# A change to a kernel

A Trainium2 kernel in raw Bass. Each change is traced through the code before it is run; then its result is given, and at the end why.

## The inputs

The reference program's inputs, by name, type and shape:

~~~text
x: float32 [2500, 512]
src: int32 [40000]
dst: int32 [40000]
L0_gnn_W: float32 [512, 512]
L0_gnn_b_w: float32 [512]
L0_gnn_a: float32 [1024]
L0_gnn_b_a: float32 []
L0_ffn_Wg: float32 [512, 8]
L0_ffn_bg: float32 [8]
L0_ffn_W1: float32 [8, 512, 256]
L0_ffn_b1: float32 [8, 256]
L0_ffn_W2: float32 [8, 256, 512]
L0_ffn_b2: float32 [8, 512]
~~~

## The kernel

This version passes the check below. Parts that the changes do not touch are left out, as marked.

~~~python
from contextlib import ExitStack
import concourse.bass as bass
from concourse import mybir
P = 128
F32 = mybir.dt.float32
F32R = mybir.dt.float32r
BF16 = mybir.dt.bfloat16
I32 = mybir.dt.int32
I16 = mybir.dt.int16
ALU = mybir.AluOpType
ACT = mybir.ActivationFunctionType
AX = mybir.AxisListType
# ... lines 13 to 15 left out
def gnn_moe_kernel(nc, x, src, dst, gnn_W, gnn_b_w, gnn_a, gnn_b_a, Wg, bg, W1, b1, W2, b2, out):
    N, D = x.shape
    E = src.shape[0]
    KT = D // P
    NT = -(-N // P)
# ... lines 21 to 30 left out
    HALF = HD + 1
    ROW = 2 * HALF + 2
    ONE, S_SRC = HD, 2 * HALF - 1
    NX, F = W1.shape[0], W1.shape[2]
    HF = F // P
# ... lines 36 to 41 stand in the diff
    with ExitStack() as ctx:
        def sb(name, shape, dt):
            return ctx.enter_context(nc.sbuf_tensor(name, shape, dt))
        def sem(name):
            return ctx.enter_context(nc.semaphore(name))
        rden = sb("rden", [P, NT], F32)
        ident = sb("ident", [P, P], F32)
        stats = sb("stats", [P, 2, 2, 6], F32)
# ... lines 50 to 55 stand in the diff
        top = [0]
        def size(shape, dt):
            n = 1
            for k in shape[1:]:
                n *= k
            return -(-n * (2 if dt in (BF16, I16) else 4) // 32) * 32
        def sg(name, shape, dt, into=None):
            top[0] += size(shape, dt)
            return (into or ctx).enter_context(nc.sbuf_tensor(name, shape, dt))
# ... lines 65 to 71 left out
        xn = sg("xn", [P, 2, 2, D], F32, early)
# ... lines 73 to 103 left out
        wa = sg("wa", [P, KT], F32, early)
        wa_hl = sg("wa_hl", [P, 2, KT], F32R, early)
        wa_rep = sg("wa_rep", [P, 2, KT, P], F32R, early)
        region3 = region2 + max(top[0] - region2, NX * (KT * F + HF * D) * 4)
        early.close()
        top[0] = 0
        W1_hi = sg("W1_hi", [P, NX, KT, F], F32R)
# ... lines 111 to 113 left out
        hot_t = sg("hot_t", [P, ITEMS, TILES], BF16, hot)
        hot_v = sg("hot_v", [P, 2, ITEMS, TILES], BF16, hot)
# ... lines 116 to 118 left out
        xg = sg("xg", [P, YR, D], F32)
        gi = sg("gi", [P, YR, 1], I32)
        si = sg("si", [P, YR, 1], I32)
        xgT = sg("xgT", [P, 2, 2, KT * P], F32R)
# ... lines 123 to 125 left out
        expert_of = sg("expert_of", [1, TILES + 4], I32)
        src_row = sg("src_row", [P, TILES], I32)
        dst_row = sg("dst_row", [P, TILES], I32)
        share = sg("share", [P, TILES], F32)
        b1_b = sg("b1_b", [P, NX, F], F32)
        b2_b = sg("b2_b", [P, NX, D], F32)
        W2_hi = sg("W2_hi", [P, NX, HF, D], F32R)
        routing = ctx.enter_context(ExitStack())
        before_routing = top[0]
# ... lines 135 to 141 stand in the diff
        part_i = sr("part_i", [P, 1], I32)
        part1 = sr("part1", [P, 1], F32)
        beyond = sr("beyond", [P, TILES], F32)
        beyond_i = sr("beyond_i", [P, TILES], I32)
        valid = sr("valid", [P, 2, NT], F32)
        below = sr("below", [P, P], F32)
        all_1 = sr("all_1", [P, P], F32)
        prob = sr("prob", [P, 2, NT], F32)
        score = sr("score", [P, NT, NX], F32)
        pr = sr("pr", [P, NT, NX], F32)
        pick = sr("pick", [P, NT, NX], F32)
        red = sr("red", [P, NT], F32)
        choice = sr("choice", [P, NX, 2, NT], F32)
        rank = sr("rank", [P, NX, ITEMS], F32)
        zeros = sr("zeros", [P, NX * ITEMS], F32)
        per = sr("per", [P, 8, NX], F32)
        per_i = sr("per_i", [P, NX], I32)
        pos = sr("pos", [P, ITEMS], F32)
        pos_i = sr("pos_i", [P, 3, ITEMS], I32)
        pos_f = sr("pos_f", [P, 2, ITEMS], F32)
        prob_b = sr("prob_b", [P, 3, ITEMS], BF16)
        prob_r = sr("prob_r", [P, 2, ITEMS], F32)
        inv = sr("inv", [P, 3, TILES], F32)
        ends = sr("ends", [1, TILES, NX], F32)
# ... lines 166 to 172 stand in the diff
        assert top[0] <= region2
        routing.close()
        top[0] = before_routing
        hidT = sg("hidT", [P, 2, 2, HF * P], F32R)
        y_b = sg("y_b", [P, 2, D], F32)
        y = sg("y", [P, YR, D], F32)
        reach("gap2", region2)
        whole = ctx.enter_context(ExitStack())
        W1_e = sg("W1_e", [P, NX, KT, F], F32, whole)
        W2_e = sg("W2_e", [P, NX, HF, D], F32, whole)
        assert top[0] <= region3
        whole.close()
        W1_lo = sg("W1_lo", [P, NX, KT, F], F32R)
        W2_lo = sg("W2_lo", [P, NX, HF, D], F32R)
        pair = [ctx.enter_context(nc.psum_tensor(f"ps{i}", [P, 2, 512], F32)) for i in range(4)]
        ps = [pair[i // 2][:, i % 2, :] for i in range(8)]
# ... lines 189 to 194 stand in the diff
            return ap.rearrange("p (a d) -> p a d", a=2)
        def features(t):
            return acc[:, bass.ds(t, 1), :, 0:HD].rearrange("p t a d -> p (t a) d")
        ld_x = [[sem(f"ld_x{s}{j}") for j in range(2)] for s in range(2)]
        ld_W, ld_edge, ld_par = sem("ld_W"), sem("ld_edge"), sem("ld_par")
        pads, ident_ok, ids_ok, zeros_ok = sem("pads"), sem("ident_ok"), sem("ids_ok"), sem("zeros_ok")
        dv = sem("dv_setup")
        W_hi, W_ok, wa_ok, edges_f, edges_ps, edges_ok = (sem(n) for n in (
            "W_hi", "W_ok", "wa_ok", "edges_f", "edges_ps", "edges_ok"))
        mm_ps, win_ok, mm_ok = sem("mm_ps"), sem("win_ok"), sem("mm_ok")
        stats_ok, std_ok, rstd_ok, xn_ok = (sem(n) for n in ("stats_ok", "std_ok", "rstd_ok", "xn_ok"))
        xT_ps, xT_hi, xT_lo = sem("xT_ps"), sem("xT_hi"), sem("xT_lo")
        h_ps, row_ok, d_ps, d_ok = (sem(n) for n in ("h_ps", "row_ok", "d_ps", "d_ok"))
        dot_ok, s_ok = sem("dot_ok"), sem("s_ok")
        st_row = [[sem(f"st_row{s}{j}") for j in range(2)] for s in range(2)]
        idx_ok = sem("idx_ok")
        got = [sem(f"got{r}") for r in range(RING)]
        exp_ok = sem("exp_ok")
        max_ok = [sem("max_ok0"), sem("max_ok1")]
        S_ok, agg_ok = sem("S_ok"), sem("agg_ok")
        xexp_ok, xmax_ok, xS_ok, xagg_ok = (sem(n) for n in ("xexp_ok", "xmax_ok", "xS_ok", "xagg_ok"))
# ... lines 216 to 225 stand in the diff
        st_x1 = sem("st_x1")
        W1_hi_ok, W2_hi_ok, W1_lo_ok, W2_lo_ok = (sem(n) for n in ("W1_hi_ok", "W2_hi_ok", "W1_lo_ok", "W2_lo_ok"))
        gi_ok, si_ok = sem("gi_ok"), sem("si_ok")
        got_x = [sem(f"got_x{r}") for r in range(YR)]
        put_y = sem("put_y")
        x_ps, x_hi, x_lo, hid_ps, hid_ok, gelu_ok, hidT_ps, hidT_hi, hidT_lo, y_ps, yb_ok, y_ok = (sem(n) for n in (
            "x_ps", "x_hi", "x_lo", "hid_ps", "hid_ok", "gelu_ok", "hidT_ps", "hidT_hi", "hidT_lo", "y_ps", "yb_ok",
            "y_ok"))
        st_out = sem("st_out")
        def experts(eng, regs, i):
            eng.load(regs, expert_of[0:1, bass.ds(i, len(regs))])
# ... lines 237 to 242 stand in the diff
                    experts(eng, regs[0:n + 1], i)
                for k in range(n):
                    step(at + k, i + k, regs[k + 1] if regs else None, regs[k] if regs else None)
            some(0, 4, 0)
            some(4, 4, 4)
            with eng.Fori(2, TILES // 4) as b:
                some(4 * b, 4, 4)
            for i in range(TILES // 4 * 4, TILES + 2):
                some(i, 1, i)
        def parts_of(i):
            return i < TILES, 1 <= i <= TILES, i >= 2
        def window_words(eng, regs, i, back=0):
            eng.load(regs, window[0:1, bass.ds(RING * i + BACK - back, len(regs))])
        def field(word, shift, mask, most):
            return nc.s_assert_within((word >> shift) & mask if shift else word & mask, 0, most,
# ... lines 258 to 268 left out
        def _(sp):
            def load_x(u, s, j):
                if u is not None:
                    tile = x[0:(NT - 1) * P, :].rearrange("(t p) d -> t p d", p=P)[bass.ds(2 * u + j, 1)]
# ... lines 273 to 297 left out
            sp.dma_start(bw_b[:, :], gnn_b_w.partition_broadcast(P)).then_inc(ld_par, 16)
            sp.dma_start(a_b[:, :, :].rearrange("p a d -> p (a d)"), gnn_a.partition_broadcast(P)).then_inc(ld_par, 16)
            sp.dma_start(ba_b[:, :], gnn_b_a.partition_broadcast(P)).then_inc(ld_par, 16)
            def step(u, s, i, ahead):
                if ahead:
                    for j in range(2):
                        sp.wait_ge(xn_ok, 2 * u + j + 1)
                        load_x(*((u + 2, s, j) if ahead == 1 or j == 0 else (None, s, j)))
                store_rows(u, s, i)
# ... lines 307 to 311 left out
            step(8, 0, 4, 0)
            step(9, 1, 4, 0)
# ... lines 314 to 318 left out
            with sp.Fori(0, NX) as e:
                sp.wait_ge(agg_ok, NG // (NX + 1) * e + 1)
                sp.dma_start(W1_e[:, bass.ds(e, 1), :, :].rearrange("p e k f -> p (e k) f"),
                             W1.rearrange("e (k p) f -> p e k f", p=P)[:, bass.ds(e, 1)]
                             .rearrange("p e k f -> p (e k) f")).then_inc(ld_W1, 16)
                sp.dma_start(W2_e[:, bass.ds(e, 1), :, :].rearrange("p e k d -> p (e k) d"),
                             W2.rearrange("e (k p) d -> p e k d", p=P)[:, bass.ds(e, 1)]
                             .rearrange("p e k d -> p (e k) d")).then_inc(ld_W2, 16)
            def load_x2(u, s, j, last=False):
                if last:
                    sp.dma_start(x_in[0:LAST, s, j, :], x[(NT - 1) * P:N, :]).then_inc(ld_x2[s][j], 16)
                else:
                    tile = x[0:(NT - 1) * P, :].rearrange("(t p) d -> t p d", p=P)[bass.ds(2 * u + j, 1)]
                    sp.dma_start(x_in[:, s, j, :], tile.rearrange("t p d -> (t p) d")).then_inc(ld_x2[s][j], 16)
            def store_xn(u, s):
                for j in range(2):
                    sp.wait_ge(xn2_ok, 2 * u + j + 1)
                    sp.dma_start(xn_table[bass.ds((2 * u + j) * P, P), :], xn[:, s, j, :]).then_inc(st_xn[s][j], 16)
            def store_x1(t):
                sp.dma_start(result[bass.ds(t * P, P), :].rearrange("p (a d) -> p a d", a=2), features(t))\
# ... lines 339 to 342 left out
                    load_x2(u + 2, s, j, last and j == 1)
                    store_x1(2 * u + j)
                store_xn(u, s)
            for u in range(2):
                for j in range(2):
# ... lines 348 to 358 stand in the diff
            x_step(NT // 2 - 4, 0)
            x_step(NT // 2 - 3, 1, last=True)
            for s in range(2):
                u = NT // 2 - 2 + s
                for j in range(2):
# ... lines 364 to 369 stand in the diff
            sp.wait_ge(st_out, 32)
        @block.gpsimd
        def _(pool):
            nc.gpsimd.memset(edge_i[:, 0, :, :], 0)
            nc.gpsimd.memset(edge_i[:, 1, :, :], 4095).then_inc(pads, 1)
            nc.gpsimd.memset(ident[:, :], 0.0).then_inc(zeros_ok, 1)
            pool.wait_ge(zeros_ok, 1)
            nc.gpsimd.affine_select(out=ident[:, :], in_=ident[:, :], compare_op=ALU.not_equal, fill=1.0, base=0,
# ... lines 378 to 382 left out
            def copy_idx(g, r):
                nc.gpsimd.tensor_copy(idx[:, r, :], srcT[:, bass.ds(GC * g, GC)]).then_inc(idx_ok, 1)
            def gather(g, r, last=False):
                pool.wait_ge(idx_ok, g + 1)
                if not (isinstance(g, int) and g < RING):
# ... lines 388 to 390 left out
                for c in range(GC):
                    nc.gpsimd.indirect_dma_start(
                        out=rows[:, r, c, :], out_offset=None, in_=table,
                        in_offset=bass.IndirectOffsetOnAxis(ap=idx[:, r, c:c + 1], axis=0)).then_inc(got[r], 16)
# ... lines 395 to 403 left out
            with pool.Fori(1, NG // RING - 1) as i:
# ... lines 405 to 411 left out
            nc.gpsimd.iota(beyond_i[:, :], pattern=[[0, TILES]], base=NTN, channel_multiplier=1)
# ... lines 413 to 423 left out
            for e in range(NX):
                pool.wait_ge(W2_hi_ok, e + 1)
                nc.gpsimd.tensor_tensor(W2_lo[:, e, :, :], W2_e[:, e, :, :], W2_hi[:, e, :, :].bitcast(F32),
                                        ALU.subtract).then_inc(W2_lo_ok, 1)
            pool.wait_ge(W1_hi_ok, 1)
            nc.gpsimd.tensor_tensor(W1_lo[:, :, :, :], W1_e[:, :, :, :], W1_hi[:, :, :, :].bitcast(F32),
                                    ALU.subtract).then_inc(W1_lo_ok, 1)
            def copy_gi(i, r):
# ... lines 432 to 461 stand in the diff
                for j in range(2):
                    pool.wait_ge(st_xn[s][j], 16 * NT // 4)
            pool.wait_ge(st_x1, 16 * (NT + 1))
# ... lines 465 to 476 stand in the diff
            pe.wait_ge(ident_ok, 1)
            def edge_columns(k):
                for j in range(CJ):
                    m = pe.transpose(ps_edge[:, j * P:(j + 1) * P], edge_f[:, k, j, :], ident[:, :])
                m.then_inc(edges_ps, 1)
            def transposes(u, s):
                for j in range(2):
                    pe.wait_ge(xn_ok, 2 * u + j + 1)
                    for k in range(KT):
                        m = pe.transpose(psT[s][k // 2][:, (k % 2) * 2 * P + j * P:(k % 2) * 2 * P + (j + 1) * P],
                                         xn[:, s, j, k * P:(k + 1) * P], ident[:, :])
                m.then_inc(xT_ps, 1)
            def products(u, s, first):
                pe.wait_ge(xT_lo, u + 1)
                three = [(0, 0), (1, 0), (0, 1)]
                for j in range(2):
                    if not first:
                        pe.wait_ge(row_ok, 2 * u + j - 1)
                    n = 0
                    for k in range(KT):
                        for a, b in three:
                            m = pe.matmul(ps_h[j][:, :], xT[:, s, a, k, j * P:(j + 1) * P], Wb[:, b, k, :],
                                          start=(n == 0), stop=(n == 3 * KT - 1))
                            n += 1
                    m.then_inc(h_ps, 1)
                if first:
# ... lines 503 to 506 left out
                for k in range(KT):
                    for a, b in three:
                        m = pe.matmul(ps_d[:, 0:2 * P], wa_rep[:, b, k, :], xT[:, s, a, k, :],
                                      start=(n == 0), stop=(n == 3 * KT - 1))
# ... lines 511 to 541 left out
            def group(g, r, i):
                pe.wait_ge(S_ok, g + 1)
                if not (isinstance(g, int) and g < 2):
# ... lines 545 to 548 left out
                with pe.If(extra > 0):
                    before = pe.snap(before_in(word))
                    with pe.Fori(0, extra) as n:
# ... lines 552 to 561 left out
            with pe.Fori(1, NG // RING) as i:
# ... lines 563 to 565 left out
            def normal_T(u, s):
                for j in range(2):
                    pe.wait_ge(xn2_ok, 2 * u + j + 1)
                    if j == 0 and not (isinstance(u, int) and u < 2):
                        pe.wait_ge(xnT_ok, u - 1)
                    for k in range(KT):
                        m = pe.transpose(psT[s][j][:, k * P:(k + 1) * P], xn[:, s, j, k * P:(k + 1) * P], ident[:, :])
# ... lines 573 to 597 stand in the diff
            pe.matmul(ps_sum[:, NX:2 * NX], all_1[:, :], per[:, 0, :], start=True, stop=True).then_inc(cnt_ps, 1)
            pe.wait_ge(hot_ok, 1)
            for v in range(2):
                for t in range(ITEMS):
                    m = pe.matmul(ps_inv[:, v * TILES:(v + 1) * TILES], hot_r[:, t, :], hot_v[:, v, t, :],
# ... lines 603 to 605 left out
            for t in range(ITEMS):
                for v in range(3):
                    m = pe.matmul(ps_share[:, 0:TILES], hot_r[:, t, :], hot_p[:, v, t, :],
                                  start=(t == 0 and v == 0), stop=(t == ITEMS - 1 and v == 2))
            m.then_inc(inv_ps, 1)
            def tile_step(i, n, e_mid, e_old):
                s, r, peeled = i % 2, i % YR, isinstance(n, int)
                new, mid, old = parts_of(i) if peeled else (True, True, True)
                three = [(0, 0), (1, 0), (0, 1)]
                if old:
                    pe.wait_ge(gelu_ok, n - 1)
                    if not (peeled and n < 3):
                        pe.wait_ge(hidT_lo, n - 2)
                    for k in range(HF):
                        m = pe.transpose(ps_hT[:, k * P:(k + 1) * P], act_h[:, s, k * P:(k + 1) * P], ident[:, :])
                    m.then_inc(hidT_ps, 1)
                if new:
                    pe.wait_ge(got_x[r], tile_count(n, i))
                    if not (peeled and n < 1):
                        pe.wait_ge(x_lo, n)
                    for k in range(KT):
                        m = pe.transpose(ps_x[:, k * P:(k + 1) * P], xg[:, r, k * P:(k + 1) * P], ident[:, :])
                    m.then_inc(x_ps, 1)
                if mid:
                    e = expert_in(pe, e_mid)
                    pe.wait_ge(x_lo, n)
                    if not (peeled and n < 3):
# ... lines 633 to 639 left out
                if old:
                    e = expert_in(pe, e_old)
                    pe.wait_ge(hidT_lo, n - 1)
                    if not (peeled and n < 4):
                        pe.wait_ge(yb_ok, n - 3)
# ... lines 645 to 658 left out
        def _(act):
            regs = [act.alloc_register(f"act_window{k}") for k in range(RING + 1)]
            def std_of(u, s):
                act.wait_ge(stats_ok, u + 1)
                nc.scalar.activation(std[:, s, :], mv[:, s, :, 1], ACT.Sqrt, bias=eps[:, :]).then_inc(std_ok, 1)
# ... lines 664 to 671 left out
            def s_dst(u):
                act.wait_ge(d_ps, u + 1)
                nc.scalar.activation(sdst_b[:, bass.ds(2 * P * u, 2 * P)], ps_d[:, 0:2 * P], ACT.Copy).then_inc(d_ok, 1)
            std_of(0, 0)
            act.wait_ge(ld_W, 16)
            nc.scalar.activation(Wb[:, 0, :, :], Wf[:, :, :], ACT.Copy).then_inc(W_hi, 1)
            high_xT(0, 0)
            std_of(1, 1)
            def step(u, s, i, ahead):
                if ahead:
                    high_xT(u + 1, 1 - s)
                    if ahead > 1:
                        std_of(u + 2, s)
                s_dst(u)
            step(0, 0, 0, 2)
            with act.Fori(0, NT // 4 - 2) as i:
                step(2 * i + 1, 1, i, 2)
                step(2 * i + 2, 0, i + 1, 2)
            step(NT // 2 - 3, 1, NT // 4 - 2, 2)
            step(NT // 2 - 2, 0, NT // 4 - 1, 1)
            step(NT // 2 - 1, 1, NT // 4 - 1, 0)
            def weights(q, r, tile):
                for k, (e, scale) in enumerate(((E1, 1.0), (E2, SLOPE))):
                    for c in range(GC):
                        bias = rows[:, r, c, S_SRC + k:S_SRC + k + 1]
                        m = nc.scalar.activation(e[:, q, c, :], sdst_b[:, bass.ds(tile * P, P)], ACT.Exp,
                                                 bias=bias, scale=scale)
                return m
            def extras(r):
                word = act.snap(regs[r])
                extra = act.snap(extra_in(word))
                with act.If(extra > 0):
                    tile, before = act.snap(tile_in(word)), act.snap(before_in(word))
                    with act.Fori(0, extra) as n:
# ... lines 706 to 717 left out
            with act.Fori(0, NG // RING) as i:
                window_words(act, regs, i, 1)
                for r in range(RING):
                    group(r, i)
            extras(RING)
# ... lines 723 to 763 stand in the diff
                    if not (peeled and n < 4):
                        act.wait_ge(y_ps, n - 3)
                    nc.scalar.activation(hidT[:, s, 0, :], ps_hT[:, 0:F], ACT.Copy).then_inc(hidT_hi, 1)
                if new:
                    act.wait_ge(x_ps, n + 1)
                    if not (peeled and n < 2):
                        act.wait_ge(hid_ps, n - 1)
                    nc.scalar.activation(xgT[:, s, 0, :], ps_x[:, :], ACT.Copy).then_inc(x_hi, 1)
                if mid:
                    act.wait_ge(hid_ok, n)
# ... lines 774 to 788 stand in the diff
        @block.vector
        def _(dve):
            regs = [dve.alloc_register(f"dve_window{k}") for k in range(RING + BACK)]
            n_dv = [0]
            def link(ins):
                n_dv[0] += 1
                ins.then_inc(dv, 1)
                dve.wait_ge(dv, n_dv[0])
# ... lines 797 to 800 left out
            def normal(u, s):
                for j in range(2):
                    dve.wait_ge(ld_x[s][j], 16 * (u // 2 + 1) if isinstance(u, int) else u * 8 + 16 - 8 * s)
# ... lines 804 to 806 left out
                for j in range(2):
                    m = nc.vector.bn_aggr(mv[:, s, j, :], stats[:, s, j, :])
                m.then_inc(stats_ok, 1)
                dve.wait_ge(std_ok, u + 1)
                nc.vector.reciprocal(rstd[:, s, :], std[:, s, :]).then_inc(rstd_ok, 1)
                dve.wait_ge(rstd_ok, 3 * u + 3)
                for j in range(2):
                    if not (isinstance(u, int) and u < 2):
                        dve.wait_ge(xT_ps, u - 1)
                    nc.vector.tensor_scalar(xn[:, s, j, :], x_in[:, s, j, :], mv[:, s, j, 0:1], rstd[:, s, j:j + 1],
                                            ALU.subtract, ALU.mult).then_inc(xn_ok, 1)
            def low_xT(u, s):
                dve.wait_ge(xT_hi, u + 1)
                for b in range(2):
                    m = nc.vector.tensor_tensor(xT[:, s, 1, 2 * b:2 * b + 2, :].rearrange("p k n -> p (k n)"),
                                                psT[s][b][:, :],
                                                xT[:, s, 0, 2 * b:2 * b + 2, :].rearrange("p k n -> p (k n)").bitcast(F32),
                                                ALU.subtract)
                m.then_inc(xT_lo, 1)
            def node_rows(u, s, i):
                for j in range(2):
# ... lines 828 to 830 left out
                    nc.vector.tensor_tensor(halves(rows[:, s, j, 0:2 * HALF])[:, :, 0:HD], halves(ps_h[j]),
                                            halves(bw_b[:, :]), ALU.add).then_inc(row_ok, 1)
# ... lines 833 to 846 left out
            nc.vector.tensor_tensor(Wb[:, 1, :, :], Wf[:, :, :], Wb[:, 0, :, :].bitcast(F32), ALU.subtract).then_inc(W_ok, 1)
# ... lines 848 to 865 left out
            def step(u, s, i, ahead):
                if ahead:
                    low_xT(u + 1, 1 - s)
                    if ahead > 1:
                        normal(u + 2, s)
                node_rows(u, s, i)
# ... lines 872 to 874 left out
            nc.vector.tensor_reduce(ch_mm[:, 1, :], edge_f[:, 1, :, :], AX.X, ALU.max).then_inc(mm_ok, 1)
# ... lines 876 to 899 left out
            nc.vector.scalar_tensor_tensor(out=window[:, :], in0=win_w[:, 1, :], scalar=1024.0, in1=win_w[:, 0, :],
                                           op0=ALU.mult, op1=ALU.add).then_inc(win_ok, 2)
# ... lines 902 to 911 left out
            def add(q, tile, count):
                a = acc[:, bass.ds(tile, 1), :, :].rearrange("p t a d -> p (t a) d")
                nc.vector.tensor_tensor(a, a, ps_agg[q][:, :, 0:HALF], ALU.add).then_inc(count, 1)
# ... lines 915 to 942 left out
            def step_of_group(g, r, i, first=False, words=None):
# ... lines 944 to 962 left out
                n_added = g - 2 if not (first and r < 3) else 0
                if first and r < 2:
# ... lines 965 to 976 left out
            for r in range(RING):
                step_of_group(r, r, 0, first=True)
            with dve.Fori(1, NG // RING) as i:
# ... lines 980 to 990 left out
            link(nc.vector.tensor_tensor(rden[:, :], rden[:, :], den, ALU.add))
            link(nc.vector.reciprocal(rden[:, :], rden[:, :]))
            nc.vector.memset(spare[:, 0:1], 0.0).then_inc(acc_ok, 1)
            def x1_of(u, s):
                for j in range(2):
                    a = features(2 * u + j)
# ... lines 997 to 1010 stand in the diff
                    m = nc.vector.bn_aggr(mv[:, s, j, :], stats[:, s, j, :])
# ... lines 1012 to 1027 stand in the diff
                normal2(2 * i, 0)
                x1_of(2 * i + 2, 0)
                normal2(2 * i + 1, 1)
            two_steps(0)
            with dve.Fori(1, NT // 4 - 1) as i:
                two_steps(i)
# ... lines 1034 to 1037 left out
            dve.wait_ge(consts_ok, 2)
            V.tensor_copy(part1[:, :], part_i[:, :])
            V.tensor_copy(count_b[:, :], count_i[:, :])
            V.tensor_copy(beyond[:, :], beyond_i[:, :])
            link(V.tensor_copy(count[:, :], count_i[:, :]))
# ... lines 1043 to 1052 stand in the diff
            link(V.tensor_tensor(pr[:, :, :], pr[:, :, :], bc_t(red[:, :]), ALU.mult))
            expert_id = count[:, 0:NX].unsqueeze(1).to_broadcast([P, NT, NX])
            for c in range(2):
                link(V.tensor_reduce(prob[:, c, :], pr[:, :, :], AX.X, ALU.max))
                link(V.tensor_tensor(pick[:, :, :], pr[:, :, :], bc_t(prob[:, c, :]), ALU.is_equal))
                link(V.scalar_tensor_tensor(out=pick[:, :, :], in0=pick[:, :, :], scalar=-float(NX), in1=expert_id,
                                            op0=ALU.mult, op1=ALU.add))
                link(V.tensor_reduce(red[:, :], pick[:, :, :], AX.X, ALU.min))
                link(V.tensor_single_scalar(red[:, :], red[:, :], float(NX), ALU.add))
                link(V.tensor_tensor(pick[:, :, :], expert_id, bc_t(red[:, :]), ALU.is_equal))
                link(V.tensor_tensor(choice[:, :, c, :], pick[:, :, :].rearrange("p t e -> p e t"),
                                     valid[:, c, :].unsqueeze(1).to_broadcast([P, NX, NT]), ALU.mult))
                if c == 0:
                    link(V.scalar_tensor_tensor(out=pr[:, :, :], in0=pick[:, :, :], scalar=-2.0, in1=pr[:, :, :],
                                                op0=ALU.mult, op1=ALU.add))
            flat = choice[:, :, :, :].rearrange("p e c t -> p (e c t)")
            by_item = choice[:, :, :, :].rearrange("p e c t -> p e (c t)")
            V.tensor_reduce(per[:, 0, :], by_item, AX.X, ALU.add).then_inc(cnt_ok, 1)
            link(V.tensor_tensor_scan(rank[:, :, :].rearrange("p e i -> p (e i)"), flat, zeros[:, :], 0.0,
                                      ALU.add, ALU.add))
            dve.wait_ge(cnt_ok, 1)
            link(V.tensor_tensor(per[:, 1, :], rank[:, :, ITEMS - 1], per[:, 0, :], ALU.subtract))
            dve.wait_ge(cnt_ps, 1)
            link(V.tensor_single_scalar(per_i[:, :], ps_sum[:, NX:2 * NX], float(P - 1), ALU.add))
            link(V.tensor_single_scalar(per_i[:, :], per_i[:, :], P.bit_length() - 1, ALU.arith_shift_right))
            link(V.tensor_copy(per[:, 2, :], per_i[:, :]))
            link(V.tensor_tensor_scan(per[:, 3, :], per[:, 2, :], zeros[:, 0:NX], 0.0, ALU.add, ALU.add))
            link(V.tensor_tensor(per[:, 5, :], per[:, 3, :], per[:, 2, :], ALU.subtract))
            link(V.scalar_tensor_tensor(out=per[:, 4, :], in0=per[:, 5, :], scalar=float(P), in1=ps_sum[:, 0:NX],
                                        op0=ALU.mult, op1=ALU.add))
            link(V.scalar_tensor_tensor(out=per[:, 6, :], in0=per[:, 4, :], scalar=-1.0, in1=per[:, 1, :],
                                        op0=ALU.add, op1=ALU.subtract))
            link(V.tensor_tensor(rank[:, :, :], rank[:, :, :], per[:, 6, :].unsqueeze(2).to_broadcast([P, NX, ITEMS]),
                                 ALU.add))
            link(V.tensor_tensor(rank[:, :, :], rank[:, :, :], by_item, ALU.mult))
# ... lines 1088 to 1096 left out
            for s in range(2):
                for j in range(2):
                    dve.wait_ge(st_xn[s][j], 16 * NT // 4)
            dve.wait_ge(xnT_ps, NT // 2)
# ... lines 1101 to 1129 left out
            link(V.scalar_tensor_tensor(out=inv[:, 0, :], in0=inv[:, 0, :], scalar=-float(NTN), in1=inv[:, 2, :],
                                        op0=ALU.mult, op1=ALU.add))
# ... lines 1132 to 1134 left out
            link(V.tensor_tensor(inv[:, 1, :], inv[:, 1, :], beyond[:, :], ALU.mult))
            link(V.tensor_tensor(dst_row[:, :], inv[:, 0, :], inv[:, 1, :], ALU.add))
            V.memset(spare[:, 0:1], 0.0).then_inc(routed, 1)
            dve.wait_ge(inv_ps, 2)
            V.tensor_copy(share[:, :], ps_share[:, 0:TILES]).then_inc(share_ok, 1)
            def tile_step(i, n, e_mid, e_old):
                s, peeled = i % 2, isinstance(n, int)
                new, mid, old = parts_of(i) if peeled else (True, True, True)
                if old:
                    dve.wait_ge(hidT_hi, n - 1)
                    nc.vector.tensor_tensor(hidT[:, s, 1, :], ps_hT[:, 0:F], hidT[:, s, 0, :].bitcast(F32),
                                            ALU.subtract).then_inc(hidT_lo, 1)
                if new:
                    dve.wait_ge(x_hi, n + 1)
                    nc.vector.tensor_tensor(xgT[:, s, 1, :], ps_x[:, :], xgT[:, s, 0, :].bitcast(F32),
                                            ALU.subtract).then_inc(x_lo, 1)
                if mid:
                    e = expert_in(dve, e_mid)
                    if not (peeled and n < 3):
                        dve.wait_ge(gelu_ok, n - 2)
                    dve.wait_ge(hid_ps, n)
                    nc.vector.tensor_tensor(hid[:, 1 - s, :], ps_hid[1 - s][:, 0:F],
                                            b1_b[:, bass.ds(e, 1), :].rearrange("p e f -> p (e f)"), ALU.add)\
                        .then_inc(hid_ok, 1)
                if old:
                    e = expert_in(dve, e_old)
                    if not (peeled and n < 4):
                        dve.wait_ge(y_ok, n - 3)
                    dve.wait_ge(y_ps, n - 1)
# ... lines 1164 to 1169 stand in the diff
def kernel(**inputs):
    import numpy as _np
    import concourse.bacc as _bacc
    from concourse import mybir as _mybir
    from concourse.bass_utils import run_bass_kernel_spmd as _run
# ... lines 1175 to 1187 left out
~~~

## The check

Each version is built for the chip and then run in the instruction-level simulator with its race detector on. The run must end, and the outputs must be finite and agree with the reference within bounds. A version can fail by a data race, a semaphore race, a deadlock, NaN or inf, wrong values, a read of memory that it has not written, or a refusal by the build. The simulator fills memory that was never written with NaN and refuses most reads of bytes that still belong to an earlier tile.

## Change 1, to the kernel above

~~~diff
--- before.py
+++ after.py
@@ -36,6 +36,7 @@
     ITEMS = 2 * NT
     TILES = (2 * N + NX * (P - 1)) // P
     YR = 4
+    LAG = YR + 2
     table = nc.dram_tensor("node_table", [NTN, ROW], F32).ap()
     xn_table = nc.dram_tensor("xn_table", [NTN, D], F32).ap()
     result = nc.dram_tensor("result", [NTN + P, D], F32).ap()
@@ -50,6 +51,7 @@
         mv = sb("mv", [P, 2, 2, 2], F32)
         std = sb("std", [P, 2, 2], F32)
         rstd = sb("rstd", [P, 2, 2], F32)
+        shift = sb("shift", [P, 2, 2], F32)
         spare = sb("spare", [P, 3], F32)
         start = sb("start", [P, 5], F32)
         eps = sb("eps", [P, 1], F32)
@@ -135,7 +137,7 @@
         def sr(name, shape, dt):
             return sg(name, shape, dt, routing)
         Wg_sb = sr("Wg_sb", [P, KT, NX], F32)
-        bg_b = sr("bg_b", [P, NX], F32)
+        bg_c = sr("bg_c", [NX, 1], F32)
         count_i = sr("count_i", [P, P], I32)
         count = sr("count", [P, P], F32)
         count_b = sr("count_b", [P, P], BF16)
@@ -166,7 +168,8 @@
         end_n = sr("end_n", [1, TILES], F32)
         transposed = ctx.enter_context(ExitStack())
         before_xnT = top[0]
-        xnT = sg("xnT", [P, 2, 2, KT * P], F32, transposed)
+        xnT = sg("xnT", [P, 2, KT, 2, P], F32, transposed)
+        logT = sg("logT", [NX, 2, 2 * P], F32, transposed)
         transposed.close()
         top[0] = before_xnT
         hot_p = sr("hot_p", [P, 3, ITEMS, TILES], BF16)
@@ -189,6 +192,7 @@
         psT = [[ps[2 * s], ps[2 * s + 1]] for s in range(2)]
         ps_h, ps_edge, ps_d = [ps[4], ps[5]], ps[6], ps[7]
         ps_agg = pair[0:3]
+        ps_logT = [ps[6], ps[7]]
         ps_logit, ps_sum, ps_inv, ps_share = ps[4], ps[5], ps[6], ps[7]
         ps_x, ps_hT, ps_hid, ps_y = ps[0], ps[1], [ps[2], ps[3]], [ps[4], ps[5]]
         def halves(ap):
@@ -216,10 +220,12 @@
         acc_ok, added, xadded = sem("acc_ok"), sem("added"), sem("xadded")
         ld_x2 = [[sem(f"ld_x2_{s}{j}") for j in range(2)] for s in range(2)]
         st_xn = [[sem(f"st_xn_{s}{j}") for j in range(2)] for s in range(2)]
+        ld_b = sem("ld_b")
         ld_late, ld_W1, ld_W2 = sem("ld_late"), sem("ld_W1"), sem("ld_W2")
         x1_ok, stats2_ok, aggr2_ok, std2_ok, rstd2_ok, xn2_ok = (sem(n) for n in (
             "x1_ok", "stats2_ok", "aggr2_ok", "std2_ok", "rstd2_ok", "xn2_ok"))
-        xnT_ps, xnT_ok, logit_ps = sem("xnT_ps"), sem("xnT_ok"), sem("logit_ps")
+        xnT_ps, xnT_ok, logT_ps, logT_ok, logit_ps = (sem(n) for n in (
+            "xnT_ps", "xnT_ok", "logT_ps", "logT_ok", "logit_ps"))
         shift_ok, exp2_ok, cnt_ok, cnt_ps = sem("shift_ok"), sem("exp2_ok"), sem("cnt_ok"), sem("cnt_ps")
         hot_ok, inv_ps, routed = sem("hot_ok"), sem("inv_ps"), sem("routed")
         consts_ok, share_ok = sem("consts_ok"), sem("share_ok")
@@ -237,6 +243,14 @@
         def expert_in(eng, reg):
             return nc.s_assert_within(eng.snap(reg), 0, NX - 1,
                                       skip_runtime_bounds_check_because="the table's words are built so")
+        def over_steps(eng, step):
+            for u in range(4):
+                step(u, u % 2)
+            with eng.Fori(2, NT // 4) as i:
+                for s in range(2):
+                    step(2 * i + s, s)
+            for u in range(NT // 2, NT // 2 + 2):
+                step(u, u % 2)
         def over_tiles(eng, regs, step):
             def some(i, n, at):
                 if regs:
@@ -348,11 +362,7 @@
                     load_x2(u, u, j)
             sp.wait_ge(acc_ok, 1)
             sp.dma_start(Wg_sb[:, :, :], Wg.rearrange("(k p) e -> p k e", p=P)).then_inc(ld_late, 16)
-            sp.dma_start(bg_b[:, :], bg.partition_broadcast(P)).then_inc(ld_late, 16)
-            sp.dma_start(b1_b[:, :, :].rearrange("p e f -> p (e f)"),
-                         b1.rearrange("e f -> (e f)").partition_broadcast(P)).then_inc(ld_late, 16)
-            sp.dma_start(b2_b[:, :, :].rearrange("p e d -> p (e d)"),
-                         b2.rearrange("e d -> (e d)").partition_broadcast(P)).then_inc(ld_late, 16)
+            sp.dma_start(bg_c[:, :], bg.rearrange("(e o) -> e o", o=1)).then_inc(ld_late, 16)
             with sp.Fori(0, 3) as i:
                 for s in range(2):
                     x_step(2 * i + s, s)
@@ -364,6 +374,10 @@
                     sp.wait_ge(x1_ok, 2 * u + j + 1)
                     store_x1(2 * u + j)
                 store_xn(u, s)
+            sp.dma_start(b1_b[:, :, :].rearrange("p e f -> p (e f)"),
+                         b1.rearrange("e f -> (e f)").partition_broadcast(P)).then_inc(ld_b, 16)
+            sp.dma_start(b2_b[:, :, :].rearrange("p e d -> p (e d)"),
+                         b2.rearrange("e d -> (e d)").partition_broadcast(P)).then_inc(ld_b, 16)
             sp.dma_start(result[NTN:NTN + P, :].rearrange("p (a d) -> p a d", a=2), features(NT - 1)).then_inc(st_x1, 16)
             sp.wait_ge(put_y, 16 * TILES)
             sp.dma_start(out[0:N // 2, :], result[0:N // 2, :]).then_inc(st_out, 16)
@@ -432,30 +446,33 @@
                 nc.gpsimd.tensor_copy(gi[:, r, :], src_row[:, bass.ds(i, 1)]).then_inc(gi_ok, 1)
             def copy_si(i, r):
                 nc.gpsimd.tensor_copy(si[:, r, :], dst_row[:, bass.ds(i, 1)]).then_inc(si_ok, 1)
-            def row_step(i, r, b):
+            def row_step(i, r):
                 peeled = isinstance(i, int)
-                has_gather, has_add = not (peeled and i >= TILES), not (peeled and i < YR)
+                has_gather, has_add = not (peeled and i >= TILES), not (peeled and i < LAG)
                 if has_gather:
                     pool.wait_ge(gi_ok, i + 1)
+                    if not (peeled and i < YR):
+                        pool.wait_ge(x_ps, i + 1 - YR)
                 if has_add:
-                    pool.wait_ge(si_ok, i - YR + 1)
-                    pool.wait_ge(y_ok, i - YR + 1)
-                    if not (peeled and i < YR + 1):
-                        pool.wait_ge(put_y, 16 * (i - YR))
-                if not (peeled and i + 1 >= TILES):
-                    if not (peeled and i + 1 < YR):
-                        pool.wait_ge(x_ps, i + 2 - YR)
-                    copy_gi(i + 1, (r + 1) % YR)
-                if not (peeled and (i + 1 < YR or i + 1 >= TILES + YR)):
-                    copy_si(i + 1 - YR, (r + 1) % YR)
+                    pool.wait_ge(si_ok, i - LAG + 1)
+                if not (peeled and (i + 1 < LAG or i + 1 >= TILES + LAG)):
+                    copy_si(i + 1 - LAG, (r + 1 - LAG) % YR)
                 if has_gather:
                     nc.gpsimd.indirect_dma_start(
                         out=xg[:, r, :], out_offset=None, in_=xn_table,
                         in_offset=bass.IndirectOffsetOnAxis(ap=gi[:, r, :], axis=0)).then_inc(got_x[r], 16)
                 if has_add:
+                    pool.wait_ge(y_ok, i - LAG + 1)
+                    if not (peeled and i < LAG + 1):
+                        pool.wait_ge(put_y, 16 * (i - LAG))
+                if not (peeled and i + 1 >= TILES):
+                    if not (peeled and i + 1 < YR):
+                        pool.wait_ge(x_ps, i + 2 - YR)
+                    copy_gi(i + 1, (r + 1) % YR)
+                if has_add:
                     nc.gpsimd.indirect_dma_start(
-                        out=result, out_offset=bass.IndirectOffsetOnAxis(ap=si[:, r, :], axis=0),
-                        in_=y[:, r, :], in_offset=None, compute_op=ALU.add).then_inc(put_y, 16)
+                        out=result, out_offset=bass.IndirectOffsetOnAxis(ap=si[:, (r - LAG) % YR, :], axis=0),
+                        in_=y[:, (r - LAG) % YR, :], in_offset=None, compute_op=ALU.add).then_inc(put_y, 16)
             pool.wait_ge(routed, 1)
             pool.wait_ge(share_ok, 1)
             for s in range(2):
@@ -465,12 +482,12 @@
             copy_gi(0, 0)
             first, body = 2 * YR, (TILES - 1 - 2 * YR) // YR
             for i in range(first):
-                row_step(i, i % YR, i // YR)
+                row_step(i, i % YR)
             with pool.Fori(2, 2 + body) as b:
                 for r in range(YR):
-                    row_step(YR * b + r, r, b)
-            for i in range(first + YR * body, TILES + YR):
-                row_step(i, i % YR, i // YR)
+                    row_step(YR * b + r, r)
+            for i in range(first + YR * body, TILES + LAG):
+                row_step(i, i % YR)
         @block.tensor
         def _(pe):
             regs = [pe.alloc_register(f"pe_window{k}") for k in range(RING)]
@@ -573,25 +590,29 @@
                 m.then_inc(xnT_ps, 1)
             def logits(u, s):
                 pe.wait_ge(xnT_ok, u + 1)
-                for j in range(2):
-                    for k in range(KT):
-                        m = pe.matmul(ps_logit[:, bass.ds((2 * u + j) * NX, NX)], xnT[:, s, j, k * P:(k + 1) * P],
-                                      Wg_sb[:, k, :], start=(k == 0), stop=(k == KT - 1))
+                if not (isinstance(u, int) and u < 2):
+                    pe.wait_ge(logT_ok, u - 1)
+                for k in range(KT):
+                    m = pe.matmul(ps_logT[s][0:NX, 0:2 * P], Wg_sb[:, k, :],
+                                  xnT[:, s, k, :, :].rearrange("p j n -> p (j n)"), start=(k == 0), stop=(k == KT - 1))
+                m.then_inc(logT_ps, 1)
+            def logits_of_nodes(u, s):
+                pe.wait_ge(logT_ok, u + 1)
+                for j in range(2):
+                    m = pe.transpose(ps_logit[:, bass.ds((2 * u + j) * NX, NX)], logT[:, s, j * P:(j + 1) * P],
+                                     ident[0:NX, 0:NX])
                 m.then_inc(logit_ps, 1)
+            def route_step(u, s):
+                peeled = isinstance(u, int)
+                if not (peeled and u >= NT // 2):
+                    normal_T(u, s)
+                if not (peeled and (u < 1 or u > NT // 2)):
+                    logits(u - 1, 1 - s)
+                if not (peeled and u < 2):
+                    logits_of_nodes(u - 2, s)
             pe.wait_ge(acc_ok, 1)
-            pe.wait_ge(ld_late, 16 * 4)
-            normal_T(0, 0)
-            def two_steps(i):
-                normal_T(2 * i + 1, 1)
-                logits(2 * i, 0)
-                normal_T(2 * i + 2, 0)
-                logits(2 * i + 1, 1)
-            two_steps(0)
-            with pe.Fori(1, NT // 4 - 1) as i:
-                two_steps(i)
-            normal_T(NT // 2 - 1, 1)
-            logits(NT // 2 - 2, 0)
-            logits(NT // 2 - 1, 1)
+            pe.wait_ge(ld_late, 16 * 2)
+            over_steps(pe, route_step)
             pe.wait_ge(cnt_ok, 1)
             pe.wait_ge(consts_ok, 2)
             pe.matmul(ps_sum[:, 0:NX], below[:, :], per[:, 0, :], start=True, stop=True)
@@ -723,41 +744,63 @@
             def std2_of(u, s):
                 act.wait_ge(aggr2_ok, u + 1)
                 nc.scalar.activation(std[:, s, :], mv[:, s, :, 1], ACT.Sqrt, bias=eps[:, :]).then_inc(std2_ok, 1)
+            def xn_of(u, s):
+                act.wait_ge(rstd2_ok, 2 * u + 2)
+                for j in range(2):
+                    if not (isinstance(u, int) and u < 2):
+                        if j == 0:
+                            act.wait_ge(xnT_ps, u - 1)
+                        act.wait_ge(st_xn[s][j], 16 * (u // 2) if isinstance(u, int) else u * 8 - 8 * s)
+                    nc.scalar.activation(halves(xn[:, s, j, :]), features(2 * u + j), ACT.Identity,
+                                         bias=shift[:, s, j:j + 1], scale=rstd[:, s, j:j + 1]).then_inc(xn2_ok, 1)
             def xnT_of(u, s):
                 act.wait_ge(xnT_ps, u + 1)
                 if not (isinstance(u, int) and u < 2):
+                    act.wait_ge(logT_ps, u - 1)
+                for j in range(2):
+                    m = nc.scalar.activation(xnT[:, s, :, j, :], psT[s][j].rearrange("p (k n) -> p k n", k=KT), ACT.Copy)
+                m.then_inc(xnT_ok, 1)
+            def logT_of(u, s):
+                act.wait_ge(logT_ps, u + 1)
+                if not (isinstance(u, int) and u < 2):
                     act.wait_ge(logit_ps, u - 1)
-                for j in range(2):
-                    m = nc.scalar.activation(xnT[:, s, j, :], psT[s][j][:, :], ACT.Copy)
-                m.then_inc(xnT_ok, 1)
+                nc.scalar.activation(logT[:, s, :], ps_logT[s][0:NX, 0:2 * P], ACT.Identity, bias=bg_c[:, :])\
+                    .then_inc(logT_ok, 1)
             def high_W2(e):
                 nc.scalar.activation(W2_hi[:, bass.ds(e, 1), :, :].rearrange("p e k d -> p (e k d)"),
                                      W2_e[:, bass.ds(e, 1), :, :].rearrange("p e k d -> p (e k d)"),
                                      ACT.Copy).then_inc(W2_hi_ok, 1)
+            def route_step(u, s):
+                peeled = isinstance(u, int)
+                if not (peeled and u >= NT // 2 - 1):
+                    std2_of(u + 1, 1 - s)
+                if not (peeled and u >= NT // 2):
+                    xn_of(u, s)
+                if not (peeled and (u < 1 or u > NT // 2)):
+                    xnT_of(u - 1, 1 - s)
+                if not (peeled and u < 2):
+                    logT_of(u - 2, s)
+                if not (peeled and not 2 <= u < NT // 2):
+                    high_W2(u - 2)
             act.wait_ge(acc_ok, 1)
+            act.wait_ge(ld_late, 16 * 2)
             act.wait_ge(ld_W1, 16 * NX)
             act.wait_ge(ld_W2, 16 * NX)
             std2_of(0, 0)
-            def two_steps(i):
-                std2_of(2 * i + 1, 1)
-                xnT_of(2 * i, 0)
-                std2_of(2 * i + 2, 0)
-                xnT_of(2 * i + 1, 1)
-                high_W2(2 * i)
-                high_W2(2 * i + 1)
-            two_steps(0)
-            with act.Fori(1, NT // 4 - 1) as i:
-                two_steps(i)
-            std2_of(NT // 2 - 1, 1)
-            xnT_of(NT // 2 - 2, 0)
-            xnT_of(NT // 2 - 1, 1)
+            over_steps(act, route_step)
             act.wait_ge(shift_ok, 1)
             nc.scalar.activation(pr[:, :, :], score[:, :, :], ACT.Exp).then_inc(exp2_ok, 1)
             act.wait_ge(xn2_ok, NT)
             act.wait_ge(st_x1, 16 * (NT + 1))
             nc.scalar.activation(W1_hi[:, :, :, :], W1_e[:, :, :, :], ACT.Copy).then_inc(W1_hi_ok, 1)
+            def share_of(m, r):
+                if not (isinstance(m, int) and m < YR):
+                    act.wait_ge(put_y, 16 * (m + 1 - YR))
+                act.wait_ge(yb_ok, m + 1)
+                nc.scalar.activation(y[:, r, :], y_b[:, r % 2, :], ACT.Copy, scale=share[:, bass.ds(m, 1)])\
+                    .then_inc(y_ok, 1)
             def tile_step(i, n, _, __):
-                s, r2, peeled = i % 2, (i - 2) % YR, isinstance(n, int)
+                s, peeled = i % 2, isinstance(n, int)
                 new, mid, old = parts_of(i) if peeled else (True, True, True)
                 if old:
                     act.wait_ge(hidT_ps, n - 1)
@@ -774,15 +817,12 @@
                     if not (peeled and n < 3):
                         act.wait_ge(hidT_ps, n - 2)
                     nc.scalar.activation(act_h[:, 1 - s, :], hid[:, 1 - s, :], ACT.Gelu_apprx_tanh).then_inc(gelu_ok, 1)
-                if old:
-                    if not (peeled and n < 2 + YR):
-                        act.wait_ge(put_y, 16 * (n - 1 - YR))
-                    act.wait_ge(yb_ok, n - 1)
-                    nc.scalar.activation(y[:, r2, :], y_b[:, s, :], ACT.Copy, scale=share[:, bass.ds(n - 2, 1)])\
-                        .then_inc(y_ok, 1)
+                if not (peeled and n < 3):
+                    share_of(n - 3, (i - 3) % YR)
             act.wait_ge(routed, 1)
             act.wait_ge(share_ok, 1)
             over_tiles(act, None, tile_step)
+            share_of(TILES - 1, (TILES - 1) % YR)
             act.wait_ge(put_y, 16 * TILES)
             act.dma_start(out[N // 2:N, :], result[N // 2:N, :]).then_inc(st_out, 16)
             act.wait_ge(st_out, 32)
@@ -997,14 +1037,14 @@
                     dve.wait_ge(ld_x2[s][j], 16 * (u // 2 + 1) if isinstance(u, int) else u * 8 + 16 - 8 * s)
                     nc.vector.scalar_tensor_tensor(out=a, in0=a, scalar=rden[:, bass.ds(2 * u + j, 1)],
                                                    in1=halves(x_in[:, s, j, :]), op0=ALU.mult, op1=ALU.add).then_inc(x1_ok, 1)
-                if not (isinstance(u, int) and u < 1):
-                    dve.wait_ge(xn2_ok, 2 * u - 2)
                 dve.wait_ge(x1_ok, 2 * u + 2)
                 nc.vector.memset(spare[:, 0:1], 0.0)
                 for j in range(2):
                     a = features(2 * u + j)
                     m = nc.vector.bn_stats(stats[:, s, j, :], a)
                 m.then_inc(stats2_ok, 1)
+                if not (isinstance(u, int) and u < 2):
+                    dve.wait_ge(rstd2_ok, 2 * u - 2)
                 dve.wait_ge(stats2_ok, u + 1)
                 nc.vector.memset(spare[:, 1:2], 0.0)
                 for j in range(2):
@@ -1012,16 +1052,12 @@
                 m.then_inc(aggr2_ok, 1)
             def normal2(u, s):
                 dve.wait_ge(std2_ok, u + 1)
+                if not (isinstance(u, int) and u < 2):
+                    dve.wait_ge(xn2_ok, 2 * u - 2)
                 nc.vector.reciprocal(rstd[:, s, :], std[:, s, :]).then_inc(rstd2_ok, 1)
-                dve.wait_ge(rstd2_ok, u + 1)
-                if not (isinstance(u, int) and u < 2):
-                    dve.wait_ge(xnT_ps, u - 1)
-                for j in range(2):
-                    if not (isinstance(u, int) and u < 2):
-                        dve.wait_ge(st_xn[s][j], 16 * (u // 2) if isinstance(u, int) else u * 8 - 8 * s)
-                    a = features(2 * u + j)
-                    nc.vector.tensor_scalar(halves(xn[:, s, j, :]), a, mv[:, s, j, 0:1], rstd[:, s, j:j + 1],
-                                            ALU.subtract, ALU.mult).then_inc(xn2_ok, 1)
+                dve.wait_ge(rstd2_ok, 2 * u + 1)
+                nc.vector.scalar_tensor_tensor(out=shift[:, s, :], in0=mv[:, s, :, 0], scalar=-1.0, in1=rstd[:, s, :],
+                                               op0=ALU.mult, op1=ALU.mult).then_inc(rstd2_ok, 1)
             x1_of(0, 0)
             def two_steps(i):
                 x1_of(2 * i + 1, 1)
@@ -1043,10 +1079,9 @@
             def bc_t(ap):
                 return ap.unsqueeze(2).to_broadcast([P, NT, NX])
             dve.wait_ge(logit_ps, NT // 2)
-            link(V.tensor_tensor(score[:, :, :], ps_logit[:, 0:NT * NX].rearrange("p (t e) -> p t e", e=NX),
-                                 bg_b[:, :].unsqueeze(1).to_broadcast([P, NT, NX]), ALU.add))
-            link(V.tensor_reduce(red[:, :], score[:, :, :], AX.X, ALU.max))
-            V.tensor_tensor(score[:, :, :], score[:, :, :], bc_t(red[:, :]), ALU.subtract).then_inc(shift_ok, 1)
+            logit = ps_logit[:, 0:NT * NX].rearrange("p (t e) -> p t e", e=NX)
+            link(V.tensor_reduce(red[:, :], logit, AX.X, ALU.max))
+            V.tensor_tensor(score[:, :, :], logit, bc_t(red[:, :]), ALU.subtract).then_inc(shift_ok, 1)
             dve.wait_ge(exp2_ok, 1)
             link(V.tensor_reduce(red[:, :], pr[:, :, :], AX.X, ALU.add))
             link(V.reciprocal(red[:, :], red[:, :]))
@@ -1164,6 +1199,7 @@
                     nc.vector.tensor_tensor(y_b[:, s, :], ps_y[s][:, :],
                                             b2_b[:, bass.ds(e, 1), :].rearrange("p e d -> p (e d)"), ALU.add)\
                         .then_inc(yb_ok, 1)
+            dve.wait_ge(ld_b, 32)
             over_tiles(dve, regs[0:5], tile_step)
 _INS = ["x", "src", "dst", "L0_gnn_W", "L0_gnn_b_w", "L0_gnn_a", "L0_gnn_b_a", "L0_ffn_Wg", "L0_ffn_bg",
         "L0_ffn_W1", "L0_ffn_b1", "L0_ffn_W2", "L0_ffn_b2"]
~~~

### Trace

1. The hunks, in order.
 - `LAG = YR + 2` is new; `shift` [P,2,2] is new.
 - `bg_b` becomes `bg_c` [NX,1]. `xnT` becomes [P,2,KT,2,P], and `logT` [NX,2,2P] joins it under `transposed`.
 - `ps_logT = [ps[6], ps[7]]`; semaphores `ld_b`, `logT_ps`, `logT_ok` are new.
 - `over_steps` is a new driver: steps 0 to 3, a `Fori(2, NT // 4)`, then NT//2 and NT//2+1.
 - SP: `ld_late` gets two loads, and the b1 and b2 loads move later on `ld_b`.
 - Pool: `row_step` adds with lag 6, gathers before the `y_ok` wait, and ends at TILES+LAG.
 - PE: logits go through `ps_logT`, then a transpose into `ps_logit`; the steps are driven by `over_steps`.
 - ACT: `xn_of` and `logT_of` are new, with `route_step` under `over_steps`; `share_of` runs one tile later.
 - DVE: `normal2` makes `rstd` and `shift` (two increments of `rstd2_ok`); waits move, the bias add goes, and `ld_b` is awaited.

2. Constants. SP runs `Fori(0, 3)` over x_step 0..5, then `x_step(NT // 2 - 4, 0)`, which must be step 6. So NT//2 = 10 and NT = 20. The literal `step(8, 0, 4, 0)` and `step(9, 1, 4, 0)` agree. The transposes of D in four 128-column pieces of a bank give KT = 4. The old `high_W2` ran in `two_steps(0)` and `Fori(1, 4)`, so e = 0..7 and NX = 8. `Fori` excludes its end: in the GNN part `act.Fori(0, NT // 4 - 2)` covers steps 1..6 before the peeled 7, 8, 9.

3. `logits`. `ps_logT[s][0:NX, 0:2 * P]` is 256 fp32, 1 KiB of one bank. Stationary `Wg_sb[:, k, :]` is [128,8] and moving `xnT[:, s, k, :, :]` is [128,256]. The output has 8 partitions, and `start=(k == 0)` begins each group. The Trainium skill on PSUM bounds one output by one bank; this fits. Bank reuse: `logits(u)` waits `logT_ok` >= u-1, so `logT_of(u-2)` has left the bank. Banks 6 and 7 next serve `ps_inv` and `ps_share`, after DVE has seen `logit_ps`, which follows every `logT_ok`. Closed.

4. `logits_of_nodes`. The input is [8,128], the identity `ident[0:NX, 0:NX]`, the output [128,8] at column (2u+j)*8, at most 160. A transpose may clear the bank's written bits, but the skill says only bits are cleared and the data stays. Nothing accumulates in bank 4 here, and DVE reads only at `logit_ps` >= 10. Closed. `bg_c` is a [8,1] bias beside an 8-partition input, and `act.wait_ge(ld_late, 16 * 2)` covers its load.

5. `xnT` and `logT` reuse. `xnT_of(u)` waits `logT_ps` >= u-1, so `logits(u-2)` has read the slot. `logT_of(u)` waits `logit_ps` >= u-1, so the transposes of u-2 are done. `normal_T(u)` waits `xnT_ok` >= u-1 before refilling `psT[s]`. Closed.

6. `shift` and `rstd`. Is either overwritten while ACT reads it? `normal2(u)` waits `xn2_ok` >= 2u-2, which `xn_of(u-2)` provides. `xn_of(u)` waits `rstd2_ok` >= 2u+2, the second increment of `normal2(u)`. For `mv`, `x1_of(u)` waits `rstd2_ok` >= 2u-2, which is `normal2(u-2)` complete. Closed.

7. The order of the routing steps, first trips. ACT issues `std2_of(0, 0)`, which needs `aggr2_ok` >= 1 from `x1_of(0)`. At u=0 it issues `std2_of(1)`, needing `aggr2_ok` >= 2. DVE's `two_steps(0)` runs `x1_of(1)` first, so this is met. `xn_of(0)` needs `rstd2_ok` >= 2, from `normal2(0)`, which needs `std2_ok` >= 1. Met. On PE, `normal_T(0)` needs `xn2_ok` >= 1 and 2, already issued by ACT.
 Middle trip, u=5 in the `Fori`: `std2_of(6)` needs `aggr2_ok` >= 7, from `x1_of(6)`. That needs `rstd2_ok` >= 10, from `normal2(4)`, earlier on DVE. `xn_of(5)` needs 12, from `normal2(5)`. `xnT_of(4)` needs `xnT_ps` >= 5, from PE step 4. `logT_of(3)` needs `logT_ps` >= 4, from PE step 4. No cycle.

8. Last trips. Which step does the guard `if not (peeled and u >= NT // 2 - 1):` exclude? It is meant to drop `std2_of(u + 1, 1 - s)` from u = 9 on. But `over_steps` runs u = 4..9 in the loop, `with eng.Fori(2, NT // 4) as i:` with `step(2 * i + s, s)`: i = 2, 3, 4 and s = 0, 1. The last is i=4, s=1, u=9. There u is a loop expression, so `peeled = isinstance(u, int)` is false and the guard keeps the call.
 The loop body therefore issues `std2_of(10, 0)` at u=9: `act.wait_ge(aggr2_ok, u + 1)` with argument 10, so `aggr2_ok` >= 11.

9. Can `aggr2_ok` reach 11? It is incremented once per `x1_of`, by `m.then_inc(aggr2_ok, 1)`. DVE prints `x1_of(0, 0)`, `two_steps(0)` (x1_of 1 and 2), and `Fori(1, NT // 4 - 1)`, i = 1..3, giving x1_of 3..8. Lines 1034 to 1037 are left out. They must hold the tail, x1_of(9) with normal2(8) and normal2(9). The diff leaves those lines unchanged, and NT = 20 leaves no eleventh step of data: `features(2 * 10)` would be node tile 20 of an `acc` addressed by tiles 0..19. The total is 10.
 The old ACT code ended its loop at `Fori(1, NT // 4 - 1)` and issued `std2_of(NT // 2 - 1, 1)` by hand as the last, needing exactly 10. That fits a total of 10. So ACT waits for 11 with 10 available.

10. What stays blocked. `std2_of(10)` precedes `xn_of(9)` in that step, so `xn2_ok` stays at 18. PE's `normal_T(9)` needs 19, SP's `store_xn(9)` needs 19, and DVE's `dve.wait_ge(logit_ps, NT // 2)` cannot pass. Only DVE increments `aggr2_ok`, and DVE is past its last `x1_of`. No engine can release ACT.

11. The other `over_steps` guards. PE's `normal_T` guard is at NT//2, which is peeled. `xn_of` likewise stops at 10. `logits(u-1)` drops u=11; `logits_of_nodes` runs 0..9. `high_W2` runs e = 0..7 with u = 2..9. Only the `std2_of` limit of NT//2-1 falls inside the loop.

12. Expert tiles. `gather(i)` waits `x_ps` >= i-3, freeing `xg[r]`. The add of tile i-6 waits `y_ok` >= i-5, from ACT's step i-3, whose gather was issued earlier. Copying `gi` i+1 waits `x_ps` >= i-2. `copy_si(i-5)` reuses the slot of tile i-9, already covered by the previous step's `put_y` wait. `share_of(m)` waits `put_y` for tile m-4. DVE's `y_ok` >= n-3 comes from ACT's step n-1. No fault there.

13. Memory overlay. `logT` adds 2 KiB over `xnT`'s 16 KiB in the `transposed` scope; the total against `region2` cannot be formed from the printed lines. The `b1_b` and `b2_b` readers in the tile phase wait `ld_b` >= 32, both loads. Closed as far as printed.

14. Weighing. The surplus `std2_of(10)` on ACT is met on every schedule and cannot be satisfied; no earlier printed access races or is illegal. The forecast is a hang in routing: ACT stops on `aggr2_ok` >= 11, and the other engines queue up behind `xn2_ok`.

Verdict before the run: it deadlocks (chance of passing: 3 in 100).

### Result

The version deadlocked.

~~~text
DeadlockException: Deadlock detected!
simulate(): machine quiescent with 20 timeline(s) still parked — deadlock:
  core 0 I-2371: parked on SemWait { wait: SyncWait { sync_type: semaphore, id: 178, ant_name: Some("xn2_ok"), wait_mode: sem_ge_reg, wait_value: None, wait_reg: Some("PE_tmp_2368") }, receive_overhead_ns: 12 }
  core 0 I-378: parked on SemWait { wait: SyncWait { sync_type: semaphore, id: 178, ant_name: Some("xn2_ok"), wait_mode: sem_ge_imm, wait_value: Some(19), wait_reg: None }, receive_overhead_ns: 0 }
  core 0 I-4769: parked on SemWait { wait: SyncWait { sync_type: semaphore, id: 175, ant_name: Some("aggr2_ok"), wait_mode: sem_ge_reg, wait_value: None, wait_reg: Some("Activation_tmp_4766") }, receive_overhead_ns: 8 }
  core 0 I-798: parked on SemWait { wait: SyncWait { sync_type: semaphore, id: 195, ant_name: Some("W2_hi_ok"), wait_mode: sem_ge_imm, wait_value: Some(8), wait_reg: None }, receive_overhead_ns: 35 }
  core 0 I-8844: parked on SemWait { wait: SyncWait { sync_type: semaphore, id: 183, ant_name: Some("logit_ps"), wait_mode: sem_ge_imm, wait_value: Some(10), wait_reg: None }, receive_overhead_ns: 7 }
[cut]
~~~

## Trying a fix

Steps 8 to 10 found it: Activation's register wait on `aggr2_ok` is `std2_of(10, 0)`, which the guard cannot drop inside `Fori(2, NT // 4)`. SP's 19 on `xn2_ok`, DVE's 10 on `logit_ps` and the parked 8 on `W2_hi_ok` follow. Step 9 must be peeled in `over_steps`.

~~~diff
--- before.py
+++ after.py
@@ -247,8 +247,8 @@
             for u in range(4):
                 step(u, u % 2)
-            with eng.Fori(2, NT // 4) as i:
+            with eng.Fori(2, NT // 4 - 1) as i:
                 for s in range(2):
                     step(2 * i + s, s)
-            for u in range(NT // 2, NT // 2 + 2):
+            for u in range(NT // 2 - 2, NT // 2 + 2):
                 step(u, u % 2)
         def over_tiles(eng, regs, step):
~~~

The loop now covers steps 4 to 7, and 8 to 11 are peeled, so the last `std2_of` is 9 and waits for ten. Each step still runs once on PE and ACT: `high_W2` keeps 0 to 7, and `xn_of` keeps its 64 on `st_xn` at 8 and 9. No memory is added. The remaining risk is a second fault in the routing tail or the expert tiles, whose rewritten add lag has not been reached. Chance of passing: 87 in 100.

The patched version passed the check.

The pass bears out the peeling: it cures the fault, adds no wait, and gives up only two looped steps, now unrolled. The rewritten tail and add lag also passed the check, though the patched version was not run on a chip. That ten `x1_of` calls exist still rests on left-out DVE lines. The "Step 9" to be peeled is u = 9 of `over_steps`, not the trace's step 9.

## Why change 1 failed

The deciding rule comes from the code: a guard on `peeled` is settled while the kernel is built and cannot act on a loop value. Before the change, ACT's lookahead `std2_of` needed no guard: its loop ended at `Fori(1, NT // 4 - 1)`, and `std2_of(NT // 2 - 1, 1)` was called by hand as the last. A chip (not run) would hang too, since the Trainium skill's hang page lists unsatisfiable semaphore waits as a cause.

The trace in hindsight. The forecast was right. Step 8 decided it, and step 9 gave the arithmetic. Step 13 is false in "`xnT`'s 16 KiB": 2 × 4 × 2 × 128 fp32 values are 2048 × 4 = 8192 bytes, 8 KiB; nothing in the verdict hung on it. Step 9's total of 10 rested on left-out DVE lines, and its size of `acc` was inferred; the parked `aggr2_ok` wait and the pass of the patched version support the total. Step 2's NT = 20 and NX = 8 agree with the printed 10, 19 and 8. The first run stopped in routing. The patched version went through step 12's expert tiles and kept step 4's transpose into `ps_logit`, and its outputs agreed with the reference. Step 13 left the space sum open; the build's assert against `region2` held.

To carry over. When a shared driver splits steps between a hardware loop and unrolled Python steps, check that every step at which a guard of the form `peeled and ...` must drop a call is an unrolled one, lookahead calls such as `u + 1` included.
